# A change to a kernel

A Trainium2 kernel in raw Bass. Each change is traced through the code before it is run; then its result is given, and at the end why.

## The inputs

The reference program's inputs, by name, type and shape:

~~~text
x: float32 [2, 256, 512]
ctx_4096: float32 [2, 512, 512]
L0_attn_Wq: float32 [512, 512]
L0_attn_Wk: float32 [512, 128]
L0_attn_Wv: float32 [512, 128]
L0_attn_Wo: float32 [512, 512]
L0_xattn_Wq: float32 [512, 512]
L0_xattn_bq: float32 [512]
L0_xattn_Wk: float32 [512, 512]
L0_xattn_bk: float32 [512]
L0_ffn_w_gate: float32 [1376, 512]
L0_ffn_w_up: float32 [1376, 512]
L0_ffn_w_down: float32 [512, 1376]
~~~

## The kernel

This version passes the check below. Parts that the changes do not touch are left out, as marked.

~~~python
from contextlib import ExitStack
import numpy as np
import concourse.bass as bass
from concourse import mybir
F32 = mybir.dt.float32
F32R = mybir.dt.float32r
F16 = mybir.dt.float16
BF16 = mybir.dt.bfloat16
ALU = mybir.AluOpType
ACT = mybir.ActivationFunctionType
AX = mybir.AxisListType
P = 128
B, T, D = 2, 256, 512
TT = B * T // P
KD = D // P
HEADS, KV, DH = 32, 8, 16
GROUP = HEADS // KV
NG = B * KV
# ... lines 19 to 23 left out
QK = (HEADS + KV) * DH
QKV = QK + KV * DH
# ... lines 26 to 32 left out
def decoder_layer(nc, x_d, ctx_d, ctxT_d, wqkv_d, wo_d, xwq_d, xwk_d, bq_d, bk_d,
                  gate_d, up_d, down_d, ident_d, mask_d, rope_d, out_d):
    stack = ExitStack()
    with stack:
        def sb(name, shape, dt=F32, where=stack):
            return where.enter_context(nc.sbuf_tensor(name, shape, dt))
        def sb_twice(name, shape, where=stack):
            first = ExitStack()
            plain = sb(name, shape, F32, first)
            first.close()
            return plain, sb(name + "_r", shape, F32R, where)
        def sem(name):
            return stack.enter_context(nc.semaphore(name))
# ... lines 46 to 76 left out
        identb = sb("identb", [P, P], BF16)
        maskb = sb("maskb", [P, P], BF16)
        maskf = sb("maskf", [P, P])
        rope = sb("rope", [P, 2, 2, DH])
# ... lines 81 to 91 left out
        vaug = sb("vaug", [P, TT, KV, 2 * DH])
# ... lines 93 to 101 left out
        mx = sb("mx", [P, 2, 2, 2, 2])
# ... lines 103 to 133 left out
        early = ExitStack()
        qs = sb("qs", [P, B, HEADS // 2, T], F32R, early)
        ks = sb("ks", [P, B, KV, T], F32R, early)
        prob = sb("prob", [P, 2, 6 * T], F32, early)
        early.close()
# ... lines 139 to 143 left out
        late = ExitStack()
        ctxT, ctx_n = [None] * B, [None] * B
        ctxT[0] = sb("ctxT0", [P, KD, CTX], F32, late)
        ctx_n[0] = sb("ctx_n0", [P, PT, D], F32, late)
        ctxT[1], ctxT1_r = sb_twice("ctxT1", [P, KD, CTX], late)
        ctx_n[1], ctx_n1_r = sb_twice("ctx_n1", [P, PT, D], late)
        gT1_hi = sb("gT1_hi", [P, KD, T], F32R, late)
        h_hi = sb("h_hi", [P, KD, B * T], F16, late)
        h_lo = sb("h_lo", [P, KD, B * T], F16, late)
        sb("late_spare", [P, KD * T], F32, late)
        gate_s = sb("gate_s", [P, 2, T], F32, late)
        inter = sb("inter", [P, 2, T], F32, late)
        in_hi = sb("in_hi", [P, 3, T], F16, late)
        in_lo = sb("in_lo", [P, 3, T], F16, late)
        late.close()
        later = ExitStack()
        xprobT_hi = sb("xprobT_hi", [P, 2, PT, P], F32R, later)
        xprobT_lo = sb("xprobT_lo", [P, 2, PT, P], F32R, later)
        later.close()
        sb("shared_places", [P, 60 * 256])
        ctx_tok[1] = sb("ctx_tok1", [P, 2, D])
        gT0 = sb("gT0", [P, KD, T])
        xprob = sb("xprob", [P, 2, CTX])
        xprobT = sb("xprobT", [P, 2, PT, P])
        ps = stack.enter_context(nc.psum_tensor("ps", [P, 8, D], F32))
        x_in = [sem(f"x_in{t}") for t in range(TT)]
        ident_in = sem("ident_in")
        wqkv_in = [sem(f"wqkv_in{k}") for k in range(KD)]
        const_in, xw_in, wo_in, raw_in = (
            sem("const_in"), sem("xw_in"), sem("wo_in"), sem("raw_in"))
        ones_placed, k_low_copied = sem("ones_placed"), sem("k_low_copied")
        k_placed, q_placed = [sem(f"k_placed{b}") for b in range(B)], [
            [sem(f"q_placed{b}{t}") for t in range(2)] for b in range(B)]
        ctxT_in, ctx_in = [sem(f"ctxT_in{b}") for b in range(B)], [sem(f"ctx_in{b}") for b in range(B)]
        m_placed = [sem("m_placed0"), sem("m_placed1")]
        out_stored = sem("out_stored")
        consts_set, bkbc_set, k_zeroed = sem("consts_set"), sem("bkbc_set"), sem("k_zeroed")
        q_zeroed = [sem("q_zeroed0"), sem("q_zeroed1")]
# ... lines 182 to 187 stand in the diff
        qkv_ps, rope_read, roped_ready = sem("qkv_ps"), sem("rope_read"), sem("roped_ready")
        hi_ready, lo_ready = sem("hi_ready"), sem("lo_ready")
        vT_sb, v_ps, v_sb = sem("vT_sb"), sem("v_ps"), sem("v_sb")
        side_full = [sem(f"side_full{s}") for s in range(4)]
# ... lines 192 to 198 stand in the diff
            sem("abs_done"), sem("inv_ready"), sem("pool_whole"), sem("dve_whole"), sem("tern_ready"))
        tot_ready, dve_step = sem("tot_ready"), sem("dve_step")
        xnb_ready, hT_hi = sem("xnb_ready"), sem("hT_hi")
        gate_ps, up_ps, gate_sb, inter_ready, in_hi_ready, in_lo_ready = (
            sem("gate_ps"), sem("up_ps"), sem("gate_sb"), sem("inter_ready"),
            sem("in_hi_ready"), sem("in_lo_ready"))
        down_ps, out_ready = sem("down_ps"), sem("out_ready")
        def bank(n, width=D):
            return ps[:, n, 0:width]
        PAIR_BANK = (4, 6, 4)
        def packed(kind, w):
            if kind == 0:
                halves = w[:, 0:2 * P].rearrange("p (t c) -> p t c", t=2)
                return [halves[:, :, 0:64].rearrange("p t (d g) -> p t d g", g=KV), halves[:, :, 64:P]]
            return [w[:, at:at + P].rearrange("p (z e m) -> p z e m", z=2, m=8)
                    for at in (2 * P * kind, 2 * P * kind + P)]
        def loaded(kind, w):
            if kind == 0:
                return [w[:, D:QK].rearrange("p (g t d) -> p t d g", g=KV, t=2),
                        w[:, QK:QKV].rearrange("p (t c) -> p t c", t=2)]
            return [w[:, 0:D].rearrange("p (m z a t e) -> p a t z e m", z=2, a=2, t=2, e=8)[:, kind - 1, t]
                    for t in range(2)]
        def slots(g):
            first = 8 * (g % 2) + 2 * (g // 2)
            return slice(first, first + 2)
# ... lines 224 to 285 left out
        def column(piece):
            bank_of = 2 if piece == ("sum", 2) else 0
            return ps[:, bank_of, T:T + 1]
        def column_no(piece):
            return [COLUMN_AT[n] for n in COLUMNS].index(piece) + 1
        def beside(it, slot):
            return BESIDE[it][slot]
# ... lines 293 to 302 left out
        take_banks([p for it in range(NG) for slot in range(3) for p in beside(it, slot)] + beside(NG, 0), (0,))
        take_banks(beside(NG, 1) + beside(NG, 2) + [p for it in range(NG + 1, NG + 4) for slot in range(3)
                                                    for p in beside(it, slot)], (2, 3, 0))
        take_banks(AFTER, (1, 0))
        def side_bank(*piece):
            return ps[:, SIDE_BANKS[side_at[piece][0]], :]
# ... lines 309 to 324 left out
        def whole(eng, unit, w, c):
# ... lines 326 to 328 left out
            rows, at, n = chunks(w)[c]
            v = raw[0:rows, at:at + n]
            unit.tensor_scalar(v, v, inv[0:rows, w:w + 1], ROUND, ALU.mult, ALU.add
# ... lines 332 to 334 left out
        def _(sp):
# ... lines 336 to 349 left out
            for z in range(2):
                sp.dma_start(ks[64 * z + 6:64 * z + 7, :, :, :].bitcast(F32), ones[0:B * KV * T // P, :]
                             ).then_inc(ones_placed, 16)
            def scatter_k(b):
                for high, copies in ((True, (0, 2)), (False, (1,))):
# ... lines 355 to 357 left out
                    for c in copies:
                        for o in range(2):
                            src = (roped_hi if high else roped_lo)[:, 0, o, b * T:(b + 1) * T]
                            sp.dma_start(ks[2 * c + o:P:8, b, :, :].bitcast(F32), src.bitcast(F32)
                                         ).then_inc(k_placed[b], 16)
            def scatter_q(pair, b, o):
                if o == 0 and pair == 1:
                    sp.wait_ge(q_zeroed[b], 1)
                for high, copies in ((True, (0, 1)), (False, (2,))):
                    sp.wait_ge(hi_ready if high else lo_ready, 2 * pair + o + (1 if high else 0))
                    src = (roped_hi if high else roped_lo)[:, pair % 2, o, b * T:(b + 1) * T]
                    for c in copies:
                        sp.dma_start(qs[2 * c + o:P:8, b, 8 * (pair - 1):8 * pair, :].bitcast(F32), src.bitcast(F32)
# ... lines 371 to 381 left out
            def place_maxima(i):
                b, g = group(i)
                sp.wait_ge(m_sb, i + 1)
                for z in range(2):
                    sp.dma_start(qs[64 * z + 6:64 * z + 7, b, slots(g), :].bitcast(F32),
                                 mT[GROUP * z:GROUP * z + GROUP, i % 2, :].bitcast(F32)
                                 ).then_inc(m_placed[i % 2], 16)
            for i in range(NG):
# ... lines 390 to 397 left out
                if i == CTX_LOAD:
                    sp.wait_ge(sT_ps, KV)
# ... lines 400 to 415 left out
            sp.wait_ge(sT_ps, NG)
# ... lines 417 to 423 left out
        def _(pool):
            nc.gpsimd.memset(neghalf[:, :], -0.5).then_inc(consts_set, 1)
            nc.gpsimd.memset(ones[:, :], 1.0).then_inc(consts_set, 1)
            nc.gpsimd.memset(vaug[:, :, :, DH:2 * DH], 1.0).then_inc(consts_set, 1)
# ... lines 428 to 436 left out
            nc.gpsimd.memset(qs[:, 1, :, :].rearrange("p s q -> p (s q)").bitcast(F32), 0.0).then_inc(q_zeroed[1], 1)
# ... lines 438 to 440 left out
            for c in range(2):
                for z in range(2):
                    nc.gpsimd.tensor_copy(angles[:, c, :, z, :, :], rope[:, :, c, 8 * c:8 * c + 8].unsqueeze(
                        3).broadcast_to([P, 2, 8, 8])).then_inc(angles_set, 1)
            root(2)
            root(3)
            for n in range(3 * KD):
                kind, k = divmod(n, KD)
                pool.wait_ge(w_high, n + 1)
                low = wqkv_lo0[:, :] if k == 0 else wqkv_lo1[:, k - 1, :]
                for to, w, high in zip(packed(kind, low), loaded(kind, wqkv[:, k, :]), packed(kind, wqkv_hi[:, k, :])):
                    ins = nc.gpsimd.tensor_tensor(to, w, high.bitcast(F32), ALU.subtract)
                ins.then_inc(w_low, 1)
            pool.wait_ge(const_in, 16 * 4)
            pool.wait_ge(ident_in, 16)
            nc.gpsimd.tensor_copy(identb[:, :], ident[:, :]).then_inc(bkbc_set, 1)
            nc.gpsimd.tensor_copy(maskb[:, :], maskf[:, :]).then_inc(bkbc_set, 1)
            nc.gpsimd.tensor_copy(bqbc[:, :, :], bqk[:, 0, :].unsqueeze(2).broadcast_to([P, KD, 32])
                                  ).then_inc(bkbc_set, 1)
            nc.gpsimd.tensor_copy(bkbc[:, :, :], bqk[:, 1, :].unsqueeze(2).broadcast_to([P, KD, P])
                                  ).then_inc(bkbc_set, 1)
            def side(pieces):
                for piece in pieces:
                    if piece[0] == "whole":
                        whole(pool, nc.gpsimd, *piece[1:])
                    if piece[0] in ("wo", "xo"):
                        root(norm_no(1 if piece[0] == "wo" else 2, piece[1]))
# ... lines 468 to 475 stand in the diff
                        nc.gpsimd.affine_select(out=v, in_=v, compare_op=ALU.is_ge, fill=0.0, base=0,
                                                pattern=[[0, GROUP], [1, P]],
                                                channel_multiplier=-1).then_inc(causal_done, 1)
                side(beside(it, 0) + beside(it, 1) + beside(it, 2))
            side(AFTER)
        @block.scalar
        def _(act):
            act.dma_start(rope[:, :, :, :], rope_d).then_inc(const_in, 16)
            act.dma_start(maskf[:, :], mask_d).then_inc(const_in, 16)
            act.dma_start(bqk[:, 0, :], bq_d).then_inc(const_in, 16)
            act.dma_start(bqk[:, 1, :], bk_d).then_inc(const_in, 16)
            def tile_T(t):
                act.wait_ge(xnT_ps, t + 1)
                nc.scalar.copy(xnT_hi[:, :, t * P:(t + 1) * P],
                               bank(t).rearrange("p (k q) -> p k q", k=KD)).then_inc(xnT_high, 1)
            def normalise(t):
                act.wait_ge(shift_ready, t - 1)
                act.wait_ge(xnT_ps, t - 1)
                nc.scalar.activation(xn[:, t % 2, :], x[:, t, :], ACT.Identity, bias=shift[:, t:t + 1],
                                     scale=rstd[:, t:t + 1]).then_inc(xn_act, 1)
            def high_weights(kind, k):
                if kind == 0:
                    act.wait_ge(wqkv_in[k], 16)
                for to, w in zip(packed(kind, wqkv_hi[:, k, :]), loaded(kind, wqkv[:, k, :])):
                    ins = nc.scalar.copy(to, w)
# ... lines 501 to 511 left out
            def sum_abs(w, c):
                rows, at, n = chunks(w)[c]
                if c == 0:
                    act.wait_ge(raw_in, 16 * [KD, 2 * KD, 1 + 3 * KD][w])
                nc.scalar.activation(tern_target(w)[0:rows, at:at + n], raw[0:rows, at:at + n], ACT.Abs,
                                     accum_out=part[0:rows, w, c:c + 1]).then_inc(abs_done, 1)
            def ternary(w, c):
                rows, at, n = chunks(w)[c]
# ... lines 520 to 522 left out
                nc.scalar.activation(tern_target(w)[0:rows, at:at + n], raw[0:rows, at:at + n], ACT.Sign,
                                     bias=neground[0:rows, :]).then_inc(tern_ready, 1)
            def xattn_prob(t):
# ... lines 526 to 528 left out
                nc.scalar.activation(xprob[:, t % 2, :], side_bank("xs", t), ACT.Exp, bias=xnb[:, t:t + 1],
                                     scale=D ** -0.5, accum_out=xsum[:, t:t + 1]).then_inc(side_done("xs", t), 1)
            def ffn_gate(n):
# ... lines 532 to 536 left out
                nc.scalar.mul(gate_s[0:r, n % 2, :], ps[0:r, 0 + n % 2, 0:T], INTER_SCALE).then_inc(gate_sb, 1)
# ... lines 538 to 543 left out
            def side(pieces):
# ... lines 545 to 617 left out
            nc.scalar.mul(qs[:, 0, :, :].rearrange("p s q -> p (s q)"),
                          ones[:, 0:1].broadcast_to([P, HEADS // 2 * T]), 0.0).then_inc(q_zeroed[0], 1)
# ... lines 620 to 631 left out
            act.wait_ge(tab_ps, 1)
            nc.scalar.copy(tab[:, :, :], bank(2).rearrange("p (c q) -> p c q", c=2)).then_inc(tab_sb, 1)
            act.wait_ge(qkv_ps, 2)
            nc.scalar.copy(vT[64:P, :, :], ps[64:P, 4:6, :]).then_inc(vT_sb, 1)
            for k in range(KD):
                high_weights(2, k)
            high_keys()
            act.wait_ge(lo_ready, 1)
            nc.scalar.copy(roped_lo[64:P, 0, :, :], roped_lo[0:64, 0, :, :].bitcast(F32)).then_inc(k_low_copied, 1)
            act.wait_ge(v_ps, 1)
            nc.scalar.copy(vaug[:, :, :, 0:DH], bank(3).rearrange("p (t g d) -> p t g d", t=TT, g=KV)
                           ).then_inc(v_sb, 1)
            high_roped(1, 0)
            high_roped(1, 1)
            act.wait_ge(qkv_ps, 6)
            raw_k = raw[:, 0:KD * INNER].rearrange("p (k n) -> p k n", k=KD)
            for k in range(KD):
                act.dma_start(raw_k[:, k, :], gate_d[k * P:(k + 1) * P, :]).then_inc(raw_in, 16)
            side(BEFORE[0:1])
            high_roped(2, 0)
            side(BEFORE[1:2])
            high_roped(2, 1)
            for it in range(NG + 4):
                side(beside(it, 0))
                i = it - 2
                if 0 <= i < NG:
# ... lines 658 to 666 stand in the diff
                if 0 <= i < NG:
                    act.wait_ge(pv_ps, i + 1)
                    if i >= 2:
                        act.wait_ge(oT_ps, i - 1)
                    nc.scalar.copy(oT[:, i % 2, :], bank(7, T)).then_inc(pv_sb, 1)
                side(beside(it, 2))
            side(AFTER)
        @block.vector
        def _(dve):
            steps = [0]
            def link(ins):
                steps[0] += 1
                ins.then_inc(dve_step, 1)
                dve.wait_ge(dve_step, steps[0])
            def tile_of(n):
                return n if n < TT else 2 * ((n - TT) // 4) + n % 2
            def stats(n):
                s = n % 4
                link(nc.vector.bn_stats(stat[:, n % 2, :], x[:, tile_of(n), :]))
                link(nc.vector.bn_aggr(mv[:, s, :], stat[:, n % 2, :]))
                if n >= TT:
                    dve.wait_ge(rstd_ready, n - 1)
                nc.vector.tensor_scalar(veps[:, s:s + 1], mv[:, s, 1:2], EPS, None, ALU.add).then_inc(var_ready, 1)
            def normalise(n, transposed):
                s = n % 4
                dve.wait_ge(rstd_ready, n + 1)
# ... lines 693 to 695 left out
            def low_tile(t):
                dve.wait_ge(xnT_high, t + 1)
                cols = slice(t * P, (t + 1) * P)
                nc.vector.tensor_tensor(xnT_lo[:, :, cols], bank(t).rearrange("p (k q) -> p k q", k=KD),
                                        xnT_hi[:, :, cols].bitcast(F32), ALU.subtract).then_inc(xnT_low, 1)
            def rotate(pair):
                rows = 64 if pair == 0 else P
                s = pair % 2
                first = PAIR_BANK[pair]
                src = ps[0:rows, first:first + 2, :].rearrange("p o (b q) -> p (o b) q", b=B)
# ... lines 706 to 710 left out
                cos, sin = turned[0:rows, s, :, :], turned_sin[0:rows, :, :]
                for c, to in ((0, cos), (1, sin)):
                    nc.vector.tensor_tensor(to.rearrange("p o (b q) -> p (o b) q", b=B), src,
                                            tab[0:rows, c, :].unsqueeze(1).broadcast_to([rows, 2 * B, T]),
# ... lines 715 to 732 left out
            nc.vector.memset(ks[:, :, :, :].rearrange("p b g q -> p (b g q)").bitcast(F32), 0.0).then_inc(k_zeroed, 1)
# ... lines 734 to 755 left out
            link(nc.vector.tensor_reduce(fold[:, :], ident[:, :].rearrange("p (j r) -> p r j", r=32), AX.X, ALU.add))
# ... lines 757 to 762 left out
            def sum_parts(w):
                dve.wait_ge(abs_done, CH[w + 1])
                nc.vector.tensor_reduce(tot[:, w:w + 1], part[:, w, :], AX.X, ALU.add).then_inc(tot_ready, 1)
# ... lines 766 to 787 left out
            def x_bias(t):
                c = slice(t, t + 1)
                wait_side(dve, "xs", t)
                link(nc.vector.tensor_reduce(xmx[:, c], side_bank("xs", t), AX.X, ALU.max))
# ... lines 792 to 809 left out
            def ffn(n):
                if n < B * IT:
# ... lines 812 to 817 left out
                    nc.vector.tensor_tensor(inter[0:r, n % 2, :], gate_s[0:r, n % 2, :], ps[0:r, 2 + n % 2, 0:T],
# ... lines 819 to 822 left out
                if n > 1 and n % IT == 1:
                    b = n // IT - 1
                    for q in range(2):
                        t = 2 * b + q
                        dve.wait_ge(down_ps, 2 * IT * b + 2 * IT - 1 + q)
                        nc.vector.scalar_tensor_tensor(out=x[:, t, :], in0=bank(4 + q), scalar=out_scale[:, 1:2],
# ... lines 829 to 860 left out
            def side(pieces):
                for piece in pieces:
                    kind, arg = piece[0], piece[1:]
                    if kind == "low":
                        name, k = arg
                        dve.wait_ge(split_hi, SPLITS.index(arg) + 1)
                        whole_chunk = split[name][0][:, k, :]
                        nc.vector.tensor_tensor(low_part(name)[:, k, :], whole_chunk,
                                                split[name][1][:, k, :].bitcast(F32), ALU.subtract
                                                ).then_inc(split_lo, 1)
                    elif piece in EVACUATED:
                        low_parts(piece)
                    elif kind == "c":
                        wait_side(dve, *piece)
                        row = crow[:, :, :]
                        nc.vector.tensor_tensor(row, side_bank(*piece)[:, 0:KD * 32].rearrange("p (k r) -> p k r", k=KD),
                                                fold[:, :].unsqueeze(1).broadcast_to([P, KD, 32]),
                                                ALU.mult).then_inc(side_done(*piece), 1)
                        wait_side_read(dve, *piece)
                        nc.vector.tensor_reduce(cvec[:, 0:KD], row, AX.X, ALU.add).then_inc(c_ready, 1)
                    elif kind == "part":
                        sum_parts(*arg)
                    elif kind == "whole":
                        whole(dve, nc.vector, *arg)
                    elif kind == "wo":
                        add_self(*arg)
                    elif kind == "n2":
                        cross_input(*arg)
                    elif kind == "xs":
                        x_bias(*arg)
                    elif kind == "xo":
                        add_cross(*arg)
                    elif kind == "n3":
                        normalise(norm_no(2, arg[0]), lambda: before(2, arg[0]))
                    elif kind == "hl":
                        h_low(arg[0])
                    elif kind == "ffn":
# ... lines 898 to 914 stand in the diff
                    dve.wait_ge(oT_ps, i + 1)
                    o = ps[:, 7, T:2 * T].rearrange("p (q h e) -> p q h e", q=2, h=GROUP)
                    link(nc.vector.reciprocal(rden[:, i % 2, :, :], o[:, :, :, DH]))
                    for q in range(2):
                        nc.vector.tensor_tensor(
                            ctx_tok[b][:, q, 4 * DH * g:4 * DH * (g + 1)].rearrange("p (h d) -> p h d", d=DH),
# ... lines 921 to 926 stand in the diff
                i = it
                if i < NG:
                    dve.wait_ge(mT_ps, i + 1)
                    if i >= 2:
                        dve.wait_ge(m_placed[i % 2], 32 * (i // 2))
                    nc.vector.tensor_scalar(mT[:, i % 2, :], ps[0:2 * GROUP, 0, 0:P], -1.0, None, ALU.mult
                                            ).then_inc(m_sb, 1)
            side(AFTER)
        @block.tensor
        def _(pe):
            def transpose_tile(to, src):
                for k in range(KD):
                    mm = nc.tensor.transpose(to[:, k * P:(k + 1) * P], src[:, k * P:(k + 1) * P], ident[:, :])
                return mm
            def tile_T(t):
                if t < 2:
                    pe.wait_ge(xn_ready, t + 1)
                else:
                    pe.wait_ge(xn_act, t - 1)
                transpose_tile(bank(t), xn[:, t % 2, :]).then_inc(xnT_ps, 1)
            def tables_T():
                pe.wait_ge(angles_set, 4)
                for c in range(2):
                    for q in range(2):
                        at = slice(c * T + q * P, c * T + (q + 1) * P)
                        mm = nc.tensor.transpose(ps[:, 2, at], angles[:, c, q, :, :, :].rearrange(
                            "p z d s -> p (z d s)"), ident[:, :])
                mm.then_inc(tab_ps, 1)
            def keys_high(b):
# ... lines 956 to 958 left out
                for k in range(KD):
                    pe.wait_ge(w_high, k + 1)
                    for o in range(2):
                        for right in (xnT_hi, xnT_lo):
                            nc.tensor.matmul(ps[:, 4 + o, cols], wqkv_hi[:, k, o * P:(o + 1) * P],
                                             right[:, k, cols], start=(k == 0 and right is xnT_hi), stop=False)
            def keys_low(b):
                cols = slice(b * T, (b + 1) * T)
                for k in range(KD):
                    pe.wait_ge(w_low, k + 1)
                    for o in range(2):
                        mm = nc.tensor.matmul(ps[:, 4 + o, cols], low_weights(k)[:, o * P:(o + 1) * P],
                                              xnT_hi[:, k, cols], start=False, stop=(k == KD - 1))
                mm.then_inc(qkv_ps, 1)
            def low_weights(k):
                return wqkv_lo0[:, :] if k == 0 else wqkv_lo1[:, k - 1, :]
            def project(pair):
# ... lines 976 to 978 left out
                for o in range(2):
                    out = bank(PAIR_BANK[pair] + o)
# ... lines 981 to 986 left out
                    for k in range(KD):
                        pe.wait_ge(w_low, KD * pair + k + 1)
                        mm = nc.tensor.matmul(out, low_weights(k)[:, cols], xnT_hi[:, k, :], start=False,
                                              stop=(k == KD - 1))
                    mm.then_inc(qkv_ps, 1)
            def values_T():
                pe.wait_ge(vT_sb, 1)
                for t in range(TT):
                    for half in range(2):
                        mm = nc.tensor.transpose(ps[:, 3, t * P + 64 * half:t * P + 64 * half + 64],
                                                 vT[64:P, half, t * P:(t + 1) * P], ident[64:P, 64:P])
                mm.then_inc(v_ps, 1)
            def three_passes(to, left, left_lo, right, right_lo):
                for k in range(KD):
                    for n, (lhs, rhs) in enumerate(((left, right), (left, right_lo), (left_lo, right))):
                        mm = nc.tensor.matmul(to, lhs(k), rhs(k), start=(k == 0 and n == 0),
                                              stop=(k == KD - 1 and n == 2))
                return mm
            def side_products(pieces):
                for piece in pieces:
# ... lines 1007 to 1014 left out
                    if kind == "a":
                        m, half = arg
                        for k in range(KD):
                            mm = nc.tensor.matmul(to[:, 0:T], xwq[:, k, m * P:(m + 1) * P],
                                                  xwk[:, k, half * T:(half + 1) * T],
                                                  start=(k == 0), stop=(k == KD - 1))
                    elif kind == "u":
                        for k in range(KD):
                            mm = nc.tensor.matmul(to[:, 0:T], bkbc[:, k, :], xwq[:, k, arg[0] * T:(arg[0] + 1) * T],
                                                  start=(k == 0), stop=(k == KD - 1))
                    elif kind == "c":
                        for k in range(KD):
                            for j in range(P // 32):
                                mm = nc.tensor.matmul(
# ... lines 1029 to 1032 left out
                    elif kind == "cc":
                        t = arg[0]
                        pe.wait_ge(norm_done, 2 * KV * (t // 2 + 1))
                        mm = transpose_tile(to, ctx_tok[t // 2][:, t % 2, :])
                    elif kind == "wo":
# ... lines 1038 to 1041 left out
                        if t >= 2:
                            wait_split(pe, "wo")
                            mm = three_passes(to, lambda k: ctx_cols1[0][:, k, cols],
                                              lambda k: ctx_cols1[1][:, k, cols],
                                              lambda k: split["wo"][1][:, k, :], lambda k: low_part("wo")[:, k, :])
                        for k in range(KD if t < 2 else 0):
                            mm = nc.tensor.matmul(to, ctx_cols[:, k, cols], wo[:, k, :],
                                                  start=(k == 0), stop=(k == KD - 1))
                    elif kind == "xT":
                        n = norm_no(*arg)
                        pe.wait_ge(xn_ready, xn_count(n))
                        mm = transpose_tile(to, xn[:, n % 2, :])
                    elif kind == "g":
# ... lines 1055 to 1060 left out
                        for j in range(2):
                            m = 2 * half + j
                            for k in range(KD):
                                mm = nc.tensor.matmul(to[:, j * T:(j + 1) * T], amat[:, k, m * P:(m + 1) * P],
                                                      xnT[:, k, b * T:(b + 1) * T],
                                                      start=(k == 0), stop=(k == KD - 1))
                    elif kind == "xs":
# ... lines 1068 to 1073 left out
                        if b == 1:
                            wait_split(pe, "ctxT")
                            mm = three_passes(to, lambda k: gT1_hi[:, k, cols], lambda k: gT1_lo[:, k, cols],
                                              lambda k: ctxT1_hi[:, k, :], lambda k: low_part("ctxT")[:, k, :])
                        for m in range(KD if b == 0 else 0):
                            mm = nc.tensor.matmul(to, gT0[:, m, cols], ctxT[b][:, m, :],
                                                  start=(m == 0), stop=(m == KD - 1))
                    elif kind == "xpT":
                        t = arg[0]
                        wait_side_read(pe, "xs", t)
                        mm = transpose_tile(to, xprob[:, t % 2, :])
                    elif kind == "xo":
                        t = arg[0]
                        wait_side_read(pe, "xpT", t)
                        pe.wait_ge(ctx_in[t // 2], 16)
                        if t >= 2:
                            wait_split(pe, "ctx")
                            mm = three_passes(to, lambda k: xprobT_hi[:, t % 2, k, :],
                                              lambda k: xprobT_lo[:, t % 2, k, :],
                                              lambda k: ctx1_hi[:, k, :], lambda k: low_part("ctx")[:, k, :])
                        for k in range(PT if t < 2 else 0):
                            mm = nc.tensor.matmul(to, xprobT[:, t % 2, k, :], ctx_n[t // 2][:, k, :],
                                                  start=(k == 0), stop=(k == PT - 1))
                    elif kind == "ffn":
                        n = arg[0]
                        if n < B * IT:
                            ffn_up(n)
                        if n >= 2:
                            ffn_down(n - 2)
                    if piece in side_at:
                        mm.then_inc(side_full[s], 1)
            def ffn_up(n):
                b, it = divmod(n, IT)
                r = inner_rows(it)
                cols = slice(it * P, it * P + r)
                if it == 0:
                    for t in (2 * b, 2 * b + 1):
                        wait_side_read(pe, "xT", 2, t)
                if n == 0:
                    for s in (2, 3):
# ... lines 1114 to 1120 stand in the diff
                    if n >= 2 and where == 2:
                        pe.wait_ge(inter_ready, n - 1)
                    for k in range(KD):
                        for h in (h_hi, h_lo):
                            mm = nc.tensor.matmul(ps[0:r, where + n % 2, 0:T], w[:, k, cols],
                                                  h[:, k, b * T:(b + 1) * T],
                                                  start=(k == 0 and h is h_hi), stop=(k == KD - 1 and h is h_lo))
                    mm.then_inc(ready, 1)
            def ffn_down(n):
                b, it = divmod(n, IT)
                r = inner_rows(it)
                pe.wait_ge(in_lo_ready, n + 1)
                if n == 0:
                    pe.wait_ge(tern_ready, CH[3])
                if n == IT:
                    pe.wait_ge(out_ready, 2)
                for q in range(2):
                    for half in (in_hi, in_lo):
                        mm = nc.tensor.matmul(bank(4 + q), half[0:r, n % 3, q * P:(q + 1) * P],
                                              down_q[0:r, it * D:(it + 1) * D],
                                              start=(it == 0 and half is in_hi),
                                              stop=(it == IT - 1 and half is in_lo))
                    mm.then_inc(down_ps, 1)
            pe.wait_ge(consts_set, 2)
            def keep_busy(n):
                for _ in range(n):
                    nc.tensor.matmul(bank(7, P), ones[:, :], ones[:, :], start=True, stop=True)
            for _ in range(WARM_UP):
                nc.tensor.matmul(bank(7), ones[:, :], ones[:, :].unsqueeze(1).broadcast_to([P, 4, P]),
# ... lines 1150 to 1152 left out
            keep_busy(4)
            tile_T(1)
            keep_busy(4)
            tile_T(2)
            keep_busy(2)
            keys_high(0)
            tile_T(3)
            keys_low(0)
            keys_high(1)
            keys_low(1)
            tables_T()
            project(1)
            values_T()
            project(2)
            pe.wait_ge(rope_read, 4)
            side_products(BEFORE)
            def scores_by_query(i):
                b, g = group(i)
                s = slots(g).start
                if i == 0:
                    pe.wait_ge(tab_sb, 1)
                    pe.wait_ge(v_sb, 1)
                    pe.wait_ge(ones_placed, 16 * 2)
                if i % KV == 0:
                    pe.wait_ge(k_placed[b], 16 * 6)
# ... lines 1178 to 1206 stand in the diff
                                    ident[:, :]).then_inc(mT_ps, 1)
            def column_sum(piece):
                if piece[0] == "dot":
                    pe.wait_ge(dot_ready, 1)
                    terms = dotp[:, :]
                else:
# ... lines 1213 to 1236 stand in the diff
                if i == 0:
                    pe.wait_ge(side_read[1], used_before[1])
                if i >= 1:
                    pe.wait_ge(pv_sb, i)
                    pe.wait_ge(norm_done, 2 * i)
                for h in range(GROUP):
                    j = h % 2 * 2 + h // 2
                    nc.tensor.matmul(ps[32 * h:32 * h + 32, 7, 0:T], vaug[:, 2 * b, g, :],
                                     prob[:, i % 2, j * T:(j + 1) * T], start=True, stop=False,
                                     tile_position=(0, 32 * h))
                for h in range(GROUP):
                    j = h % 2 * 2 + h // 2
                    mm = nc.tensor.matmul(ps[32 * h:32 * h + 32, 7, P:T], vaug[:, 2 * b + 1, g, :],
                                          prob[:, i % 2, 4 * T + j * P:4 * T + (j + 1) * P], start=False,
                                          stop=True, tile_position=(0, 32 * h))
                mm.then_inc(pv_ps, 1)
            def output_T(i):
                pe.wait_ge(pv_sb, i + 1)
                for q in range(2):
                    mm = nc.tensor.transpose(ps[:, 7, T + q * P:T + (q + 1) * P], oT[:, i % 2, q * P:(q + 1) * P],
                                             ident[:, :])
                mm.then_inc(oT_ps, 1)
# ... lines 1259 to 1269 stand in the diff
                if 0 <= it - 3 < NG:
                    weighted_values(it - 3)
                side_products(beside(it, 2))
                if it in COLUMN_AT:
                    pe.wait_ge(max_done, 2 * min(it + 1, NG))
                    column_sum(COLUMN_AT[it])
                if it < NG:
                    if it in COLUMN_AT:
                        pe.wait_ge(column_read, column_no(COLUMN_AT[it]))
                    maxima_T(it)
            pe.wait_ge(norm_done, 2 * NG)
            side_products(AFTER)
def kernel(**inputs):
    import concourse.bacc as _bacc
    from concourse.bass_utils import run_bass_kernel_spmd as _run
    a = {k: np.asarray(v) for k, v in inputs.items()}
    order = [(2 * n + par) * GROUP + h for n in range(KV // 2) for h in range(GROUP) for par in range(2)]
    wq = a["L0_attn_Wq"].reshape(D, HEADS, DH)[:, order].reshape(D, D)
    freq = (1.0 / np.float32(500000.0) ** (np.arange(0, DH, 2, dtype=np.float32) / np.float32(DH))).astype(np.float32)
    angle = (np.arange(T, dtype=np.float32)[:, None] * freq[None]).astype(np.float32)
    cos, sin = np.cos(angle), np.sin(angle)
    table = np.stack([np.concatenate([cos, cos], 1), np.concatenate([-sin, sin], 1)], 1)
    rope = np.ascontiguousarray(table.reshape(2, P, 2, DH).transpose(1, 0, 2, 3).astype(np.float32))
    mask = np.where(np.arange(P)[None, :] > np.arange(P)[:, None], np.float32(MASKED), np.float32(0)).astype(np.float32)
    arrays = {
# ... lines 1295 to 1309 left out
~~~

## The check

Each version is built for the chip and then run in the instruction-level simulator with its race detector on. The run must end, and the outputs must be finite and agree with the reference within bounds. A version can fail by a data race, a semaphore race, a deadlock, NaN or inf, wrong values, a read of memory that it has not written, or a refusal by the build. The simulator fills memory that was never written with NaN and refuses most reads of bytes that still belong to an earlier tile.

## Change 1, to the kernel above

~~~diff
--- before.py
+++ after.py
@@ -182,6 +182,7 @@
         dot_ready, c_ready, neground_set = sem("dot_ready"), sem("c_ready"), sem("neground_set")
         var_ready, rstd_ready, xn_ready = sem("var_ready"), sem("rstd_ready"), sem("xn_ready")
         shift_ready, xn_act = sem("shift_ready"), sem("xn_act")
+        first_rows, second_rows = sem("first_rows"), sem("second_rows")
         xnT_ps, xnT_high, xnT_low = sem("xnT_ps"), sem("xnT_high"), sem("xnT_low")
         angles_set = sem("angles_set")
         tab_ps, tab_sb, w_high, w_low = sem("tab_ps"), sem("tab_sb"), sem("w_high"), sem("w_low")
@@ -192,7 +193,7 @@
         side_read = [sem(f"side_read{s}") for s in range(4)]
         column_ps, column_read = sem("column_ps"), sem("column_read")
         split_hi, split_lo, evacuated_hi = sem("split_hi"), sem("split_lo"), sem("evacuated_hi")
-        low_ps, smax_ps, max_done, mT_ps, m_sb = sem("low_ps"), sem("smax_ps"), sem("max_done"), sem("mT_ps"), sem("m_sb")
+        smax_ps, max_done, mT_ps, m_sb = sem("smax_ps"), sem("max_done"), sem("mT_ps"), sem("m_sb")
         sT_ps, exp_done, causal_done = sem("sT_ps"), sem("exp_done"), sem("causal_done")
         pv_ps, pv_sb, oT_ps, norm_done = sem("pv_ps"), sem("pv_sb"), sem("oT_ps"), sem("norm_done")
         abs_done, inv_ready, pool_whole, dve_whole, tern_ready = (
@@ -468,8 +469,8 @@
             for it in range(NG + 4):
                 i = it - 2
                 if 0 <= i < NG:
-                    for first in (4 * T, 0):
-                        pool.wait_ge(exp_done, 2 * i + (1 if first else 2))
+                    pool.wait_ge(exp_done, i + 1)
+                    for first in (0, 4 * T):
                         width = T if first == 0 else P
                         v = prob[:, i % 2, first:first + GROUP * width].rearrange(
                             "p (h q) -> p h q", h=GROUP)[:, :, 0:P]
@@ -658,9 +659,7 @@
                     act.wait_ge(sT_ps, i + 1)
                     if i >= 2:
                         act.wait_ge(pv_ps, i - 1)
-                    nc.scalar.activation(prob[:, i % 2, 4 * T:6 * T].rearrange("p (z q) -> p z q", z=2),
-                                         ps[:, 2:4, T:2 * T], ACT.Exp, scale=DH ** -0.5).then_inc(exp_done, 1)
-                    nc.scalar.activation(prob[:, i % 2, 0:4 * T], ps[:, 4:6, :].rearrange("p a b -> p (a b)"),
+                    nc.scalar.activation(prob[:, i % 2, :], ps[:, 3:6, :].rearrange("p a b -> p (a b)"),
                                          ACT.Exp, scale=DH ** -0.5).then_inc(exp_done, 1)
                 side(beside(it, 1))
                 i = it - 3
@@ -898,17 +897,6 @@
                         ffn(*arg)
             dve.wait_ge(consts_set, 3)
             for it in range(NG + 4):
-                i = it
-                if i < NG:
-                    dve.wait_ge(low_ps, i + 1)
-                    if i >= 2:
-                        dve.wait_ge(mT_ps, i - 1)
-                    nc.vector.tensor_reduce(mx[:, i % 2, :, :, 0], ps[:, 2:4, 0:T].rearrange(
-                        "p z (h k) -> p z h k", h=2), AX.X, ALU.max).then_inc(max_done, 1)
-                    dve.wait_ge(smax_ps, i + 1)
-                    nc.vector.tensor_reduce(mx[:, i % 2, :, :, 1], ps[:, 0:2, :].rearrange(
-                        "p z (h k) -> p z h k", h=2), AX.X, ALU.max).then_inc(max_done, 1)
-                side(beside(it, 0))
                 i = it - 4
                 if 0 <= i < NG:
                     b, g = group(i)
@@ -921,6 +909,17 @@
                             o[:, q, :, 0:DH],
                             rden[:, i % 2, q, :].unsqueeze(2).broadcast_to([P, GROUP, DH]),
                             ALU.mult).then_inc(norm_done, 1)
+                i = it
+                if i < NG:
+                    dve.wait_ge(smax_ps, i + 1)
+                    if i >= 2:
+                        dve.wait_ge(mT_ps, i - 1)
+                    nc.vector.tensor_reduce(mx[:, i % 2, :, :, 0], bank(2).rearrange("p (z h k) -> p z h k", z=2, h=2),
+                                            AX.X, ALU.max).then_inc(max_done, 1)
+                    nc.vector.tensor_reduce(mx[:, i % 2, :, :, 1],
+                                            ps[:, 0:2, :].rearrange("p z (h k) -> p z h k", h=2),
+                                            AX.X, ALU.max).then_inc(max_done, 1)
+                side(beside(it, 0))
                 side(beside(it, 1) + beside(it, 2))
                 if it in COLUMN_AT:
                     take_column(COLUMN_AT[it])
@@ -1114,7 +1113,7 @@
                         pe.wait_ge(side_read[s], used[s])
                     pe.wait_ge(column_read, len(COLUMNS))
                     pe.wait_ge(tern_ready, CH[2])
-                    pe.wait_ge(exp_done, 2 * NG)
+                    pe.wait_ge(exp_done, NG)
                 if n >= 2:
                     pe.wait_ge(gate_sb, n - 1)
                 for w, where, ready in ((gate_q, 0, gate_ps), (up_q, 2, up_ps)):
@@ -1178,29 +1177,33 @@
                 if i % 4 == 0:
                     pe.wait_ge(q_placed[b][g % 2], 16 * 6)
                 if i >= 1:
-                    pe.wait_ge(max_done, 2 * i - 1)
-                if i >= 3:
-                    pe.wait_ge(exp_done, 2 * (i - 3) + 1)
-                tri = maskb[:, :].unsqueeze(1).broadcast_to([P, 2, P])
+                    pe.wait_ge(max_done, 2 * i)
+                tri = maskb[:, :].unsqueeze(1)
                 rows = [slice(64 * z, 64 * z + 64) for z in range(2)]
-                for z in range(2):
-                    nc.tensor.matmul(ps[:, 2 + z, 0:T].rearrange("p (h k) -> p h k", h=2), identb[:, :], tri,
-                                     start=True, stop=False, skip_group_check=True)
-                for h in range(2):
-                    for z in range(2):
-                        mm = nc.tensor.matmul(ps[:, 2 + z, h * P:(h + 1) * P], qs[rows[z], b, s + h, 0:P],
-                                              ks[rows[z], b, g, 0:P], start=False, stop=True, skip_group_check=True)
-                mm.then_inc(low_ps, 1)
+                def mask_late(z):
+                    nc.tensor.matmul(bank(z).rearrange("p (h k) -> p h k", h=2)[:, :, P:2 * P], identb[:, :],
+                                     tri.broadcast_to([P, 2, P]), start=True, stop=False, skip_group_check=True)
+                def early(z, h):
+                    return nc.tensor.matmul(ps[:, 2, (2 * z + h) * P:(2 * z + h + 1) * P], qs[rows[z], b, s + h, 0:P],
+                                            ks[rows[z], b, g, 0:P], start=False, stop=True, skip_group_check=True)
+                def late(z, h):
+                    nc.tensor.matmul(ps[:, z, h * T:(h + 1) * T], qs[rows[z], b, s + h, P:T],
+                                     ks[rows[z], b, g, :], start=False, stop=True, skip_group_check=True)
+                nc.tensor.matmul(bank(2).rearrange("p (h k) -> p h k", h=4), identb[:, :],
+                                 tri.broadcast_to([P, 4, P]), start=True, stop=False, skip_group_check=True)
+                mask_late(1)
+                early(0, 0)
+                late(1, 0)
+                early(0, 1).then_inc(first_rows, 1)
+                late(1, 1)
                 if i >= 1:
                     pe.wait_ge(m_sb, i)
-                for z in range(2):
-                    nc.tensor.matmul(bank(z).rearrange("p (h k) -> p h k", h=2)[:, :, P:2 * P], identb[:, :], tri,
-                                     start=True, stop=False, skip_group_check=True)
-                for h in range(2):
-                    for z in range(2):
-                        mm = nc.tensor.matmul(ps[:, z, h * T:(h + 1) * T], qs[rows[z], b, s + h, P:T],
-                                              ks[rows[z], b, g, :], start=False, stop=True, skip_group_check=True)
-                mm.then_inc(smax_ps, 1)
+                mask_late(0)
+                late(0, 0)
+                late(0, 1)
+                pe.wait_ge(first_rows, i + 1)
+                early(1, 0)
+                early(1, 1).then_inc(smax_ps, 1)
             def maxima_T(i):
                 pe.wait_ge(max_done, 2 * (i + 1))
                 nc.tensor.transpose(ps[0:2 * GROUP, 0, 0:P], mx[:, i % 2, :, :, :].rearrange("p z h q -> p (z h q)"),
@@ -1213,24 +1216,27 @@
                     pe.wait_ge(tot_ready, piece[1] + 1)
                     terms = tot[:, piece[1]:piece[1] + 1]
                     if piece == ("sum", 2):
-                        pe.wait_ge(exp_done, 2 * NG)
+                        pe.wait_ge(max_done, 2 * NG)
                 nc.tensor.matmul(column(piece), ones[:, :], terms, start=True, stop=True).then_inc(column_ps, 1)
             def scores_by_key(i):
                 b, g = group(i)
                 pe.wait_ge(m_placed[i % 2], 32 * (i // 2 + 1))
                 if i >= 1:
-                    pe.wait_ge(exp_done, 2 * i)
+                    pe.wait_ge(exp_done, i)
                 else:
                     pe.wait_ge(rope_read, 6)
                 rows = [slice(64 * z, 64 * z + 64) for z in range(2)]
-                for z in range(2):
-                    nc.tensor.matmul(bank(4 + z), ks[rows[z], b, g, 0:P], qs[rows[z], b, slots(g), :],
+                def early(z):
+                    nc.tensor.matmul(bank(3 + z), ks[rows[z], b, g, 0:P], qs[rows[z], b, slots(g), :],
                                      start=True, stop=True)
-                pe.wait_ge(max_done, 2 * min(i + 3, NG) - 1)
-                for z in range(2):
-                    mm = nc.tensor.matmul(ps[:, 2 + z, T:2 * T], ks[rows[z], b, g, P:T],
-                                          qs[rows[z], b, slots(g), P:T], start=True, stop=True)
-                mm.then_inc(sT_ps, 1)
+                def late(z):
+                    return nc.tensor.matmul(ps[:, 5, z * T:(z + 1) * T], ks[rows[z], b, g, P:T],
+                                            qs[rows[z], b, slots(g), P:T], start=True, stop=True)
+                early(0)
+                late(1).then_inc(second_rows, 1)
+                early(1)
+                pe.wait_ge(second_rows, i + 1)
+                late(0).then_inc(sT_ps, 1)
             def weighted_values(i):
                 b, g = group(i)
                 pe.wait_ge(causal_done, 2 * (i + 1))
@@ -1259,11 +1265,11 @@
             pe.wait_ge(bkbc_set, 4)
             pe.wait_ge(consts_set, 3)
             for it in range(NG + 4):
+                if 0 <= it - 4 < NG:
+                    output_T(it - 4)
                 if it < NG:
                     scores_by_query(it)
                 side_products(beside(it, 0))
-                if 0 <= it - 4 < NG:
-                    output_T(it - 4)
                 if 0 <= it - 2 < NG:
                     scores_by_key(it - 2)
                 side_products(beside(it, 1))
~~~

### Trace

1. Hunks in order.
 - Semaphores: `first_rows` and `second_rows` are added and `low_ps` is removed, a net gain of one.
 - Pool: waits `exp_done` at i+1; causal order is now (0, 4T).
 - ACT: one Exp over banks 3 to 5 into all 6T columns of `prob[:, i % 2, :]`.
 - DVE: normalisation (i = it-4) moves ahead of the maxima, and both maxima wait on `smax_ps`. The early maximum reads bank 2.
 - `ffn_up`: `exp_done` NG.
 - `scores_by_query`: early products in bank 2, late ones in banks 0 and 1.
 - `column_sum`: ("sum", 2) waits `max_done` 2·NG.
 - `scores_by_key`: banks 3, 4, 5.
 - PE loop: `output_T(it - 4)` comes first.

2. Are the query shapes right? The mask on bank 2 is `h=4` by P, 512 columns, one full bank, start=True. early(z,h) writes 128 columns at (2z+h)·128: 0, 128, 256, 384. M is 128 queries (0:P), N is 128 keys. DVE reads `(z h k)` with z=2, h=2, k=128, so column (2z+h)·128+k lands in mx[:, i%2, z, h, 0]. Late products keep bank z and h·256, and their reduction is unchanged. `tri` is [P,1,P], broadcast to 4 or 2 in the middle dimension, on the moving operand. The layouts agree.

3. Are the written bits right? The bank-2 mask clears the bank and sets all 512 columns, so the four early products add to it. No second start falls in bank 2 before the read. mask_late(z) clears bank z and sets only columns P:2P of each h. late(z,h), start=False, then overwrites 0:P and adds on P:2P, which is the intended mask. In bank 5, late(1) starts and writes 256:512; late(0) starts, clears bits but not data, and writes 0:256. Nothing accumulates there afterwards, so both halves survive.

4. Do different row tiles meet in one bank? The Trainium skill's PSUM page says two TensorE writes from different row tiles of one tiling mode into one bank and quadrant collide, with software responsible for separation. Bank 2 takes rows 0:64 from early(0,·) and rows 64:128 from early(1,·).
 - Sequence at i=0: mask2, mask1, early(0,0), late(1,0) in bank 1, early(0,1) incrementing `first_rows` to 1, late(1,1) in bank 1, mask0, late(0,0) and late(0,1) in bank 0, wait `first_rows` ≥ 1, early(1,0), early(1,1).
 - i=7 waits for 8, and the last trip waits for NG; each trip adds one. The increment sits on the matmul itself, so it signals completion. early(0,0) is covered because matmuls complete in program order.
 - Bank 1 sees only row tile 1 and bank 0 only tile 0, after full-height masks whose rows overlap either tile.
 - Bank 5: late(1) increments `second_rows`, early(1) goes to bank 4, and `pe.wait_ge(second_rows, i + 1)` stands before late(0). In `scores_by_key`, banks 3 and 4 have one tile each.

5. Does `smax_ps` on early(1,1) cover late(0,1), a different row tile? The TensorE page states that matmuls end in program order even across tiles, so the last increment covers them. The same rule makes `sT_ps` on late(0) cover early(1).

6. Are the query banks free in time? At i≥1, `max_done` 2i means both reductions of i-1 have finished, freeing banks 1 and 2. Bank 0 also holds the transposed maxima; `m_sb` i precedes mask_late(0). At i=1 these are 2 and 1; at the last trip 2(NG-1) and NG-1. At i=0, bank 2 held the tables and bank 3 the values; `tab_sb` and `v_sb` are waited. maxima_T(i) waits 2(i+1). The column in bank 0 is read before maxima_T through `column_read`. The mx slot is guarded by `mT_ps` i-1, the count after maxima_T(i-2).

7. Are banks 3 to 5 free? The key scores wait `exp_done` i, one increment per group. At i=0, `rope_read` 6 covers pair 2 in banks 4 and 5, and bank 3 was covered by `v_sb` at it=0. Removing the `max_done` wait is sound because query scores no longer touch bank 3 or above.

8. Does prob keep its layout? Bank 3 goes to 0:2T, bank 4 to 2T:4T, bank 5 to 4T:6T. Bank 5 at z·256 holds two slots of 128, hence j = 2z + slot, as the reader's `4 * T + j * P` expects. Exp covers 1536 fp32 elements, below ScalarE's stated PSUM limit, and waits `pv_ps` i-1 before reusing the slot. Pool handles width T at 0 and width P at 4T after `exp_done` i+1; two `causal_done` increments still match 2(i+1).

9. Does the reordering deadlock? Trip it=4: PE's output_T(0) needs `pv_sb` 1. ACT makes it in its trip 3 from `pv_ps` 1, which PE issued in trip 3. DVE's trip 4 waits `oT_ps` 1 and normalises group 0, then waits `smax_ps` 5. PE's query scores for 4 need `max_done` 8 and `m_sb` 4, both from DVE's trip 3. weighted_values(1) needs `norm_done` 2, supplied first in DVE's trip 4. At it=NG+3, output_T(NG-1) uses `pv_sb` NG from trip NG+2, and the final `norm_done` 2·NG follows. No cycle.

10. Does bank 7 collide after the move? output_T(i) waits for ACT's copy, `pv_sb` i+1. Its upper half was last read by norm(i-1), already awaited in weighted_values(i). The next weighted_values waits for norm(i). Each engine's access is ordered.

11. Are bank 2's tail uses safe? ("sum", 2) sits at column T of bank 2, whose last score reader is the maximum of NG-1; `max_done` 2·NG is exactly that. Exp no longer reads bank 2. `ffn_up(0)` writes banks 0 to 3 after all columns are read and `exp_done` NG, the full count. PE had already passed `max_done` 2·NG in maxima_T(NG-1).

12. What stays unseen? The SIDE_BANKS table, waits at 1007-1014, and the placement of `ctx_tok[0]` are left out. A hidden wait on the old `exp_done` count or an alias exposed by earlier normalisation cannot be excluded. The semaphores declared in print stay under the 256 on the core, of which some are reserved.

13. Weighing: no fault follows from the printed lines. The riskiest new access is early(1,0) into bank 2 after early(0,1) from the other row tile, closed by `pe.wait_ge(first_rows, i + 1)`; bank 5 is closed likewise by `second_rows`. The forecast is a pass, with the remainder on omitted lines.

Verdict before the run: it passes the check (chance of passing: 86 in 100).

### Result

The version passed the check. It also gave the right result on a Trainium2 chip.

## Why change 1 passed

A near version failed with a data race:

~~~text
PsumBankConflict: PSUM bank conflict (core 0): PE WRITE(ps) and the earlier PE WRITE(ps) both use PSUM bank 2, partitions 0-31, and nothing orders them: the earlier instruction is PE instruction #150 and engine PE is only synchronized with PE instructions through #113. PSUM collision: two Tensor Engine matmuls from different row tiles (stationary operands at SBUF partitions 0 and 64, tiling mode 64x128) write the same PSUM bank quadrant (partitions 0-127 and 0-127) without ordering. The PE array runs different row tiles of one tiling mode concurrently; on trn2 this is NRT error 1004 (PSUM_COLLISION) at 4 or more fp32 columns per matmul and silently wrong sums at 1-2 columns.
[cut]
~~~

From that version to this one:

~~~diff
--- before.py
+++ after.py
@@ -183,4 +183,5 @@
         var_ready, rstd_ready, xn_ready = sem("var_ready"), sem("rstd_ready"), sem("xn_ready")
         shift_ready, xn_act = sem("shift_ready"), sem("xn_act")
+        first_rows, second_rows = sem("first_rows"), sem("second_rows")
         xnT_ps, xnT_high, xnT_low = sem("xnT_ps"), sem("xnT_high"), sem("xnT_low")
         angles_set = sem("angles_set")
@@ -1192,14 +1193,16 @@
                                  tri.broadcast_to([P, 4, P]), start=True, stop=False, skip_group_check=True)
                 mask_late(1)
-                for h in range(2):
-                    early(0, h)
-                    late(1, h)
+                early(0, 0)
+                late(1, 0)
+                early(0, 1).then_inc(first_rows, 1)
+                late(1, 1)
                 if i >= 1:
                     pe.wait_ge(m_sb, i)
                 mask_late(0)
-                for h in range(2):
-                    late(0, h)
-                    mm = early(1, h)
-                mm.then_inc(smax_ps, 1)
+                late(0, 0)
+                late(0, 1)
+                pe.wait_ge(first_rows, i + 1)
+                early(1, 0)
+                early(1, 1).then_inc(smax_ps, 1)
             def maxima_T(i):
                 pe.wait_ge(max_done, 2 * (i + 1))
@@ -1231,6 +1234,7 @@
                                             qs[rows[z], b, slots(g), P:T], start=True, stop=True)
                 early(0)
-                late(1)
+                late(1).then_inc(second_rows, 1)
                 early(1)
+                pe.wait_ge(second_rows, i + 1)
                 late(0).then_inc(sT_ps, 1)
             def weighted_values(i):
~~~

The easiest place to break is bank 2. `early(0, h)` reads stationary rows 0:64 and `early(1, h)` reads rows 64:128, and both write `ps[:, 2, ...]` on all 128 partitions. The message gives the rule: matmuls from different row tiles of one tiling mode run concurrently, so two that write one PSUM bank quadrant need an order. The Trainium skill's PSUM page likewise leaves this synchronisation to software.

The near version had the same four early products in bank 2, with `early(1, h)` interleaved after `late(0, h)` and no wait on a `z=0` product. Its run stopped at bank 2, row tiles 0 and 64, with PE synchronised only through #113 while the earlier write was #150. The pair is likely an `early(1, h)` against an `early(0, h)`.

Here `early(0, 1).then_inc(first_rows, 1)` and `pe.wait_ge(first_rows, i + 1)` stand between them. The semaphore gains one per group, so i + 1 is exact. `early(0, 0)` is covered because matmuls end in program order (TensorE page).

Bank 5 has the same shape: `late(1).then_inc(second_rows, 1)` and `pe.wait_ge(second_rows, i + 1)` precede `late(0)`. The message stops at bank 2, so a bank 5 failure without that wait is likely but not run. Banks 0, 1, 3 and 4 each take score products of only one 64-row tile.

The trace in hindsight. The forecast was right. Step 4 decided it, finding the two row tiles in banks 2 and 5 and the waits between them; steps 6 and 7 closed reuse by other engines.

Step 11 is false in "`ffn_up(0)` writes banks 0 to 3". The output is `ps[0:r, where + n % 2, 0:T]` with `where` 0 and 2, so n = 0 writes banks 0 and 2, and n = 1 writes 1 and 3. The waits at n = 0 still precede both.

Step 12 left `SIDE_BANKS`, the omitted waits and the place of `ctx_tok[0]` open. The passing run shows no fault from them in the simulator; the chip run shows a right result only for this version.

To carry over. When score products are repacked so that matmuls of one tiling mode with stationary rows 0:64 and 64:128 write one PSUM bank quadrant, check for a completion semaphore and wait on PE, or an explicit PE drain, between the last write of one row tile and the first of the other, in every bank so shared.
